# A change to a kernel

A Trainium2 kernel in Tile for eight cores. Each change is traced through the code before it is run; then its result is given, and at the end why.

## The inputs

From the reference program:

~~~python
kernel_name = 'mk_xattn_ffn_d1_seqx_r8_72af74'
~~~

The reference program's inputs, by name, type and shape, before any split over the cores:

~~~text
x: bfloat16 [4, 512, 128]
ctx_1024: bfloat16 [4, 77, 128]
L0_xattn_Wq: bfloat16 [128, 128]
L0_xattn_Wk: bfloat16 [128, 128]
L0_xattn_Wv: bfloat16 [128, 128]
L0_xattn_gru_wih: bfloat16 [384, 128]
L0_xattn_gru_whh: bfloat16 [384, 128]
L0_xattn_gru_bih: bfloat16 [384]
L0_xattn_gru_bhh: bfloat16 [384]
L0_xattn_slot_norm_w: bfloat16 [128]
L0_xattn_input_norm_w: bfloat16 [128]
L0_ffn_Wg: bfloat16 [128, 8]
L0_ffn_Wu: bfloat16 [8, 128, 256]
L0_ffn_Wd: bfloat16 [8, 256, 128]
L0_ffn_W1: bfloat16 [128, 256]
L0_ffn_W2: bfloat16 [256, 128]
~~~

## The kernel

This version passes the check below.

~~~python
import concourse.bass as bass
import concourse.tile as tile
from concourse import mybir
from concourse.libnrt import (
    PhysicalAddress,
    get_dma_mask_from_physical,
    logical_to_physical_core_id,
)
from concourse.masks import make_identity
F32 = mybir.dt.float32
BF = mybir.dt.bfloat16
ALU = mybir.AluOpType
ACTF = mybir.ActivationFunctionType
AX = mybir.AxisListType
ENG = mybir.EngineType
P = 128
D = 128
M = 77
H = 256
E = 8
SCALE = D ** -0.5
EPS_HI, EPS_LO = 9.98377799987793e-07, 1.622538547962904e-09
LN_SCALE = -0.5 * 4.852030263919617
LN_SET = "natural_log_exp_and_others"
TANH_SET = "exp_and_others"
GELU_SET = "gelu_and_others"
def input_shard_spec():
    return {
        "x": (("core_a", "core_b"), "hbm", None),
        "ctx_1024": (("core_a", "core_b"), None, None),
    }
def route(arm, rank, n, skew=False):
    base = arm.logical - arm.logical % 8
    dst = logical_to_physical_core_id(base + rank, arm.node_id_4, trn_type="TRN2")
    mask = get_dma_mask_from_physical(int(arm) % 128, dst)
    got = [e for e in range(16) if mask >> e & 1]
    got = got[-n:] if skew else got[:n]
    assert len(got) == n
    return PhysicalAddress.from_phys(dst).pnc, sum(1 << e for e in got)
def kernel(tc: tile.TileContext, ins: dict, outs: list) -> None:
    nc = tc.nc
    ins = {k: v[:] for k, v in ins.items()}
    x = ins["x"]
    ctx = ins["ctx_1024"]
    out = outs[0][:]
    V, S, G, T = nc.vector, nc.scalar, nc.gpsimd, nc.tensor
    from contextlib import ExitStack
    es = ExitStack()
    with es:
        es.enter_context(tc.manual_schedule(engines={ENG.PE, ENG.Activation, ENG.DVE, ENG.SP}))
        cst = es.enter_context(tc.sbuf_pool(name="cst", bufs=1))
        wk = es.enter_context(tc.sbuf_pool(name="wk", bufs=2))
        xt = cst.tile([P, 2, D], BF, name="xt")
        ctx_sb = cst.tile([M, D], BF, name="ctx_sb")
        wk_ = cst.tile([P, D], BF, name="wk_")
        wq_ = cst.tile([P, D], BF, name="wq_")
        wv_ = cst.tile([P, D], BF, name="wv_")
        wih = cst.tile([P, 3, D], BF, name="wih")
        whh = cst.tile([P, 3, D], BF, name="whh")
        brow = cst.tile([2, 3, D], BF, name="brow")
        bhn = cst.tile([P, 1], BF, name="bhn")
        wn0 = cst.tile([P, 1], BF, name="wn0")
        wn1 = cst.tile([P, 1], BF, name="wn1")
        wg = cst.tile([P, E], BF, name="wg")
        wu = cst.tile([P, E + 1, 2 * D], BF, name="wu")
        wd = cst.tile([P, E + 1, 2, D], BF, name="wd")
        nc.sync.dma_start(out=xt[:], in_=x[0].rearrange("(t p) d -> p t d", t=2))
        S.dma_start(out=wq_[:], in_=ins["L0_xattn_Wq"])
        nc.sync.dma_start(out=wk_[:], in_=ins["L0_xattn_Wk"])
        nc.sync.dma_start(out=wn1[:], in_=ins["L0_xattn_input_norm_w"].rearrange("(d o) -> d o", o=1))
        S.dma_start(out=ctx_sb[:], in_=ctx[0])
        nc.sync.dma_start(out=wn0[:], in_=ins["L0_xattn_slot_norm_w"].rearrange("(d o) -> d o", o=1))
        nc.sync.dma_start(out=wih[:], in_=ins["L0_xattn_gru_wih"].rearrange("(c p) d -> p c d", p=P))
        nc.sync.dma_start(out=wv_[:], in_=ins["L0_xattn_Wv"])
        nc.sync.dma_start(out=whh[:], in_=ins["L0_xattn_gru_whh"].rearrange("(c p) d -> p c d", p=P))
        nc.sync.dma_start(out=brow[0:1], in_=ins["L0_xattn_gru_bih"].rearrange("(o c d) -> o c d", o=1, c=3))
        nc.sync.dma_start(out=brow[1:2], in_=ins["L0_xattn_gru_bhh"].rearrange("(o c d) -> o c d", o=1, c=3))
        nc.sync.dma_start(out=bhn[:], in_=ins["L0_xattn_gru_bhh"][2 * D : 3 * D].rearrange("(d o) -> d o", o=1))
        nc.sync.dma_start(out=wg[:], in_=ins["L0_ffn_Wg"])
        def load_ffn():
            V.memset(wu[:, 0, 0:2], 0.0)
            nc.sync.dma_start(out=wu[:, 0:E], in_=ins["L0_ffn_Wu"].rearrange("e d f -> d e f"))
            nc.sync.dma_start(out=wu[:, E], in_=ins["L0_ffn_W1"])
            nc.sync.dma_start(out=wd[:, 0:E], in_=ins["L0_ffn_Wd"].rearrange("e (p c) d -> p e c d", c=2))
            nc.sync.dma_start(out=wd[:, E], in_=ins["L0_ffn_W2"].rearrange("(p c) d -> p c d", c=2))
        S.preload_act_table_set(LN_SET)
        idb = cst.tile([P, P], BF, name="idb")
        make_identity(nc, idb[:])
        every = [cst.tile([64, 8, 2, D], BF, name=f"every{t}") for t in range(2)]
        ones = cst.tile([P, P], BF, name="ones")
        V.memset(ones[:], 1.0)
        rcv = cst.tile([M, 6], F32, name="rcv")
        V.memset(rcv[:], 0.0)
        e1 = cst.tile([P, 2], F32, name="e1")
        V.memset(e1[:, 0:1], 1e-11)
        V.memset(e1[:, 1:2], 1e-5)
        eps6 = cst.tile([P, 1], F32, name="eps6")
        V.memset(eps6[:], 1e-6)
        lns = cst.tile([M, 1], F32, name="lns")
        V.memset(lns[:], LN_SCALE)
        invd = cst.tile([P, P], BF, name="invd")
        V.memset(invd[:], 1.0 / D)
        half = cst.tile([2, H], BF, name="half")
        V.memset(half[:], 0.5)
        onr = cst.tile([2, H], BF, name="onr")
        V.memset(onr[:], 1.0)
        cmat = cst.tile([P, P], BF, name="cmat")
        nhalf = cst.tile([P, 2], F32, name="nhalf")
        V.memset(nhalf[:], -0.5)
        epsr = cst.tile([1, P], F32, name="epsr")
        V.memset(epsr[:], 1.0)
        epl = cst.tile([2, M], BF, name="epl")
        V.memset(epl[:], EPS_LO)
        V.memset(epl[0:1], EPS_HI)
        eps2 = cst.tile([1, 2], F32, name="eps2")
        V.memset(eps2[:], 1e-6)
        epsd = cst.tile([2, D], BF, name="epsd")
        V.memset(epsd[:], 3.7103891372680664e-06)
        V.memset(epsd[0:1], 0.0031585693359375)
        snd = cst.tile([M, 6], F32, name="snd")
        for t in range(2):
            G.tensor_copy(every[t][0:1, 0, 0, 0:1], idb[0:1, 0:1])
            G.memset(every[t][:].rearrange("q r u d -> q (r u d)").bitcast(F32), 0.0)
        cc = es.enter_context(
            tc.collective(replica_groups=[list(range(8))], shared_outs=[rcv[:], every[0][:], every[1][:]], sems=8)
        )
        def swap(km, kz):
            n = 2
            for arm in tc.SwitchCoreId([ENG.Pool], n=512):
                pnc, mask = route(arm, (arm.logical % 8) ^ 1, n)
                for k in (km, kz):
                    cc.remote_dma(
                        rcv[:, k : k + 1], snd[:, k : k + 1], remote_sem=cc.sems[k],
                        pid=pnc, routing_id=arm.pa.rid, dma_engine_mask=mask,
                    )
            for k in (km, kz):
                cc.wait_inc(cc.sems[k], n, acquire=[rcv[:, k : k + 1]])
        gmat = cst.tile([P, M], BF, name="gmat")
        vw = cst.tile([M, 3 * D], BF, name="vw")
        whT = cst.tile([P, 3, D], BF, name="whT")
        wiT = cst.tile([P, 3, D], BF, name="wiT")
        bm = cst.tile([P, 3 * D], BF, name="bm")
        h16 = cst.tile([P, H], BF, name="h16")
        hhf = cst.tile([P, H], BF, name="hhf")
        xT = cst.tile([P, H], BF, name="xT")
        zh = cst.tile([P, H], BF, name="zh")
        p16 = cst.tile([P, H], BF, name="p16")
        rsc = cst.tile([M, 1], F32, name="rsc")
        rss = cst.tile([M, 1], F32, name="rss")
        ctxs = cst.tile([M, D], BF, name="ctxs")
        ctxT2 = cst.tile([P, M], BF, name="ctxT2")
        wgf = cst.tile([P, E], F32, name="wgf")
        bhh_n = cst.tile([P, 1], F32, name="bhh_n")
        sl = [slice(t * P, (t + 1) * P) for t in range(2)]
        def reorder(dst, src):
            V.tensor_copy(
                dst[:].rearrange("p (t u q) -> p t u q", t=2, u=2),
                src[:].rearrange("p (t q u) -> p t u q", t=2, u=2),
            )
        ps1_cm = tc.psum_pool(name="ps1", bufs=1)
        ps1 = ps1_cm.__enter__()
        def bank(tag, shape, dt=F32):
            return ps1.tile(shape, dt, name="ps_" + tag, tag=tag)
        wide = ones[:].rearrange("p (o d) -> p o d", o=1).broadcast_to([P, 4, P])
        def warm(n, cut=4):
            for k in range(n):
                m = cut if k == n - 1 else 4
                T.matmul(idle[:, 0:m], ones[:], wide[:, 0:m], start=True, stop=True)
        idle = bank("c", [P, 4, P])
        warm(6)
        ap = bank("r1", [P, D])
        T.matmul(ap[:], wk_[:], wq_[:], start=True, stop=True)
        st = cst.tile([P, 2, 6], F32, name="st")
        ag = cst.tile([P, 2, 2], F32, name="ag")
        for t in range(2):
            V.bn_stats(st[:, t], xt[:, t])
        for t in range(2):
            V.bn_aggr(ag[:, t], st[:, t])
        lva = cst.tile([P, 2, 2], F32, name="lva")
        vr = cst.tile([P, 2, 2], F32, name="vr")
        S.activation(lva[:, 0], ag[:, :, 1], ACTF.Ln, scale=1.0 + 1e-6, bias=e1[:, 0:1])
        S.activation(vr[:, 0], lva[:, 0], ACTF.Exp, scale=-0.5)
        aT = cst.tile([P, D], BF, name="aT")
        V.tensor_copy(aT[:], ap[:])
        wn1f = cst.tile([P, 1], F32, name="wn1f")
        V.tensor_copy(wn1f[:], wn1[:])
        ctp = bank("r0", [P, M], BF)
        T.transpose(ctp[:], ctx_sb[:], idb[0:M, 0:M])
        warm(1)
        ctxT = cst.tile([P, M], BF, name="ctxT")
        S.activation(ctxT[:], ctp[:], ACTF.Copy, scale=wn1f[:])
        gp = bank("x0", [P, M])
        T.matmul(gp[:], aT[:], ctxT[:], start=True, stop=True)
        sn = cst.tile([P, 2, D], BF, name="sn")
        snT = cst.tile([P, H], BF, name="snT")
        snp = bank("x1", [P, H], BF)
        for t in range(2):
            V.tensor_scalar(sn[:, t], xt[:, t], ag[:, t, 0:1], vr[:, 0, t : t + 1], ALU.subtract, ALU.mult)
            T.transpose(snp[:, sl[t]], sn[:, t], idb[:])
        warm(1)
        V.tensor_scalar(gmat[:], gp[:], wn0[:], None, ALU.mult)
        reorder(snT, snp)
        wTp = bank("z", [P, 3, D], BF)
        for c in range(3):
            T.transpose(wTp[:, c], wih[:, c], idb[:])
        sraw = bank("s", [M, H])
        T.matmul(sraw[:], gmat[:], snT[:], start=True, stop=True)
        warm(1)
        h0 = cst.tile([P, 2, D], BF, name="h0")
        hp = bank("b", [P, H], BF)
        junk = wk.tile([M, D], F32, name="junk")
        cms = wk.tile([M, 1], F32, name="cms")
        lrc = wk.tile([M, 1], F32, name="lrc")
        S.activation(lva[:, 1], ag[:, :, 1], ACTF.Ln, bias=e1[:, 1:2])
        S.activation(vr[:, 1], lva[:, 1], ACTF.Exp, scale=-0.5)
        S.activation(junk[:], ctx_sb[:], ACTF.Square, accum_out=cms[:])
        S.activation(lrc[:], cms[:], ACTF.Ln, scale=1.0 / D, bias=eps6[0:M])
        S.activation(rss[:], lrc[:], ACTF.Exp, scale=-0.5, bias=lns[:])
        S.activation(wiT[:, 0:2], wTp[:, 0:2], ACTF.Copy, scale=0.5)
        S.copy(wiT[:, 2], wTp[:, 2])
        S.activation(rsc[:], lrc[:], ACTF.Exp, scale=-0.5)
        for t in range(2):
            V.tensor_scalar(h0[:, t], xt[:, t], ag[:, t, 0:1], vr[:, 1, t : t + 1], ALU.subtract, ALU.mult)
        bp = bank("r1", [P, 3 * D])
        T.matmul(bp[:], wv_[:], wiT[:].rearrange("p c d -> p (c d)"), start=True, stop=True)
        for it in range(3):
            last = it == 2
            km, kz = 2 * it, 2 * it + 1
            nmx = snd[:, km : km + 1]
            zz = snd[:, kz : kz + 1]
            ee = wk.tile([M, H], BF, name="ee")
            if it == 0:
                nm0 = wk.tile([M, 1], F32, name="nm0")
                V.tensor_reduce(nm0[:], sraw[:], AX.X, ALU.max, negate=True)
                V.tensor_scalar(nmx, nm0[:], rss[:], None, ALU.mult)
                V.tensor_copy(bm[:], bp[:])
                S.activation(ee[:], sraw[:], ACTF.Exp, bias=nmx, scale=rss[:], accum_out=zz)
            else:
                lms = wk.tile([M, H], F32, name="lms")
                rsb = wk.tile([M, H], F32, name="rsb")
                ssn = wk.tile([M, H], F32, name="ssn")
                mx = wk.tile([M, 2], F32, name="mx")
                for t in range(2):
                    S.activation(lms[:, sl[t]], msb[t][:], ACTF.Ln)
                for t in range(2):
                    S.activation(rsb[:, sl[t]], lms[:, sl[t]], ACTF.Exp, scale=-0.5)
                    V.tensor_tensor_reduce(
                        ssn[:, sl[t]], sraw[:, sl[t]], rsb[:, sl[t]], 1.0, -3.0e38, ALU.mult, ALU.max, mx[:, t : t + 1]
                    )
                V.tensor_scalar(nmx, mx[:, 0:1], mx[:, 1:2], -1.0, ALU.max, ALU.mult)
                S.activation(ee[:], ssn[:], ACTF.Exp, bias=nmx, accum_out=zz)
            swap(km, kz)
            if it == 0:
                for t in range(2):
                    T.transpose(hp[:, sl[t]], h0[:, t], idb[:])
                wTp2 = bank("x0", [P, 3, D], BF)
                for c in range(3):
                    T.transpose(wTp2[:, c], whh[:, c], idb[:])
                warm(2)
                vp = bank("r0", [M, 3 * D])
                T.matmul(vp[:], ctxT[:], bm[:], start=True, stop=True)
            dm = wk.tile([M, 1], F32, name="dm")
            ff = wk.tile([M, 1], F32, name="ff")
            V.tensor_scalar(dm[:], nmx, rcv[:, km : km + 1], 80.0, ALU.subtract, ALU.min)
            S.activation(ff[:], dm[:], ACTF.Exp)
            if it == 0:
                reorder(h16, hp)
                S.activation(vw[:], vp[:], ACTF.Copy, scale=rsc[:])
            zhp = bank("z", [P, 2, H])
            zp, hnp = zhp[:, 0], zhp[:, 1]
            xps, rps = [None, None], [None, None]
            def reset_bias(t):
                rps[t] = bank(f"r{t}", [P, P])
                T.matmul(rps[t][:], brow[:, 0], half[:, 0:P], start=True, stop=False)
            def reset_state(t):
                T.matmul(rps[t][:], whT[:, 0], h16[:, sl[t]], start=False, stop=True)
            def new_bias(t):
                xps[t] = bank(f"x{t}", [P, P])
                T.matmul(xps[t][:], brow[0:1, 2], onr[0:1, 0:P], start=True, stop=True)
            def update_bias():
                T.matmul(zp, brow[:, 1], half[:], start=True, stop=True, skip_group_check=True)
            def update_state():
                T.matmul(zp, whT[:, 1], h16[:], start=False, stop=True, skip_group_check=True)
            def new_half():
                for t in range(2):
                    T.matmul(xps[t][:], idb[:], hns[:, sl[t]], start=False, stop=True, skip_group_check=True)
            def new_state():
                T.matmul(hnp, whT[:, 2], h16[:], start=it > 0, stop=True, skip_group_check=True)
            rpb = bank("b", [P, 2 * P])
            rp = rpb[:, 0:2]
            def sums_floor():
                T.matmul(rp, epsr[:], eps2[:], start=True, stop=True)
            if it == 0:
                update_bias()
                new_bias(1)
                reset_bias(1)
                sums_floor()
            else:
                new_state()
                update_bias()
                update_state()
                new_bias(0)
                new_bias(1)
                for t in range(2):
                    reset_bias(t)
                    reset_state(t)
                warm(4)
                sums_floor()
            hns = wk.tile([P, H], BF, name="hns")
            if it > 0:
                V.tensor_scalar(hhf[:], h16[:], 0.5, None, ALU.mult)
            S.preload_act_table_set(TANH_SET)
            zt = wk.tile([M, 1], F32, name="zt")
            V.scalar_tensor_tensor(zt[:], rcv[:, kz : kz + 1], ff[:], zz, ALU.mult, ALU.add)
            w16 = wk.tile([M, 1], BF, name="w16")
            with nc.allow_low_precision(reason="matmul operand"):
                V.reciprocal(w16[:], zt[:])
            if it == 0:
                V.tensor_scalar(whT[:], wTp2[:], 0.5, None, ALU.mult)
                load_ffn()
                V.tensor_scalar(bhh_n[:], bhn[:], 0.5, None, ALU.mult)
            for t in range(2):
                T.matmul(rp[:, t : t + 1], ee[:, sl[t]], w16[:], start=False, stop=True, skip_group_check=True)
            if it == 0:
                update_state()
                reset_state(1)
            else:
                warm(1)
            vwz = wk.tile([M, 3 * D], BF, name="vwz")
            if it > 0:
                V.tensor_scalar(vwz[:], vw[:], w16[:], None, ALU.mult)
            rr = wk.tile([P, 2], BF, name="rr")
            with nc.allow_low_precision(reason="matmul operand"):
                V.reciprocal(rr[:], rp)
            if it == 0:
                V.tensor_scalar(vwz[:], vw[:], w16[:], None, ALU.mult)
                V.tensor_scalar(ctxs[:], ctx_sb[:], rss[:], None, ALU.mult)
            else:
                V.tensor_scalar(hns[:], hnp, bhh_n[:], None, ALU.add)
            rrb = [rpb[0:M, P : 2 * P], bank("s", [M, P])[:]]
            for t in range(2):
                T.matmul(rrb[t], rr[:, t : t + 1].broadcast_to([P, M]), idb[:], start=True, stop=True, skip_group_check=True)
            if it == 0:
                reset_bias(0)
                reset_state(0)
                new_state()
            else:
                warm(2, cut=3)
            pp = wk.tile([M, H], BF, name="pp")
            tr = wk.tile([P, H], BF, name="tr")
            t1 = wk.tile([P, H], BF, name="t1")
            nn = wk.tile([P, H], BF, name="nn")
            tz = wk.tile([P, H], BF, name="tz")
            def new_update(t):
                T.matmul(xps[t][:], vwz[:, 2 * D : 3 * D], pp[:, sl[t]], start=False, stop=True, skip_group_check=True)
            for t in range(2):
                V.tensor_tensor(pp[:, sl[t]], ee[:, sl[t]], rrb[t], ALU.mult)
                T.matmul(rps[t][:], vwz[:, 0:D], pp[:, sl[t]], start=False, stop=True, skip_group_check=True)
                if it > 0:
                    new_update(t)
            if it == 0:
                new_bias(0)
                for t in range(2):
                    new_update(t)
            if it == 0:
                V.tensor_scalar(hns[:], hnp, bhh_n[:], None, ALU.add)
            T.matmul(zp, vwz[:, D : 2 * D], pp[:], start=False, stop=True, skip_group_check=True)
            new_half()
            for t in range(2):
                S.activation(tr[:, sl[t]], rps[t][:], ACTF.Tanh)
                V.tensor_tensor(t1[:, sl[t]], tr[:, sl[t]], hns[:, sl[t]], ALU.mult)
            if it == 0:
                ctp2 = bank("r1", [P, M], BF)
                T.transpose(ctp2[:], ctxs[:], idb[0:M, 0:M])
                V.tensor_scalar(hhf[:], h16[:], 0.5, None, ALU.mult)
                V.tensor_scalar(ctxT2[:], ctp2[:], wn1f[:], None, ALU.mult)
            for t in range(2):
                T.matmul(xps[t][:], idb[:], t1[:, sl[t]], start=False, stop=True, skip_group_check=True)
            if last:
                x2t = [bank("s", [P, D]), bank("b", [P, D])]
                for t in range(2):
                    T.matmul(x2t[t][:], onr[:, 0:P], epsd[:], start=True, stop=False)
                for t in range(2):
                    T.matmul(x2t[t][:], xT[:, sl[t]], cmat[:], start=False, stop=False)
            if it == 0:
                gp2 = bank("r0", [P, M])
                T.matmul(gp2[:], aT[:], ctxT2[:], start=True, stop=True)
            if it == 1:
                xp = bank("r0", [P, H], BF)
                for t in range(2):
                    T.transpose(xp[:, sl[t]], xt[:, t], idb[:])
            if not last:
                msb = [bank("b", [M, P]), bank("r1", [M, P])]
                for t in range(2):
                    T.matmul(msb[t][:], epl[:], onr[:, 0:P], start=True, stop=False)
            if not last:
                warm(3)
            S.activation(tz[:], zp, ACTF.Tanh)
            for t in range(2):
                S.activation(nn[:, sl[t]], xps[t][:], ACTF.Tanh)
            zc = wk.tile([P, H], BF, name="zc")
            V.tensor_scalar(zc[:], tz[:], -0.5, 0.5, ALU.mult, ALU.add)
            if not last:
                V.scalar_tensor_tensor(zh[:], tz[:], 1.0, hhf[:], ALU.add, ALU.mult)
                S.preload_act_table_set(LN_SET)
                sq = wk.tile([P, H], BF, name="sq")
                sraw = bank("s", [M, H])
                V.tensor_tensor(p16[:, sl[0]], nn[:, sl[0]], zc[:, sl[0]], ALU.mult)
                V.tensor_tensor(p16[:, sl[1]], nn[:, sl[1]], zc[:, sl[1]], ALU.mult)
                for t in range(2):
                    V.tensor_tensor(h16[:, sl[t]], p16[:, sl[t]], zh[:, sl[t]], ALU.add)
                for t in range(2):
                    V.tensor_tensor(sq[:, sl[t]], h16[:, sl[t]], h16[:, sl[t]], ALU.mult)
                    T.matmul(msb[t][:], invd[:, 0:M], sq[:, sl[t]], start=False, stop=True)
                if it == 0:
                    V.tensor_scalar(gmat[:], gp2[:], wn0[:], None, ALU.mult)
                T.matmul(sraw[:], gmat[:], h16[:], start=True, stop=True)
                if it == 1:
                    reorder(xT, xp)
                if it == 0:
                    V.tensor_scalar(cmat[:], idb[:], 1.0 / D, None, ALU.subtract)
                    V.tensor_copy(wgf[:], wg[:])
        y16 = [cst.tile([P, D], BF, name=f"y16_{t}") for t in range(2)]
        xh16 = cst.tile([P, H], BF, name="xh16")
        x2f = cst.tile([P, H], F32, name="x2f")
        sq2 = cst.tile([P, D], BF, name="sq2")
        vs2 = cst.tile([P, 2], F32, name="vs2")
        rs2 = cst.tile([P, 2], F32, name="rs2")
        rs16 = cst.tile([P, 2], BF, name="rs16")
        cw = cst.tile([P, 2, E], F32, name="cw")
        x2c = [bank("r0", [P, P]), bank("r1", [P, P])]
        def center(t, src, done=False):
            T.matmul(x2t[t][:], src[:, sl[t]], cmat[:], start=False, stop=done)
            T.matmul(x2c[t][:], cmat[:], src[:, sl[t]], start=False, stop=done)
        for t in range(2):
            T.matmul(x2c[t][:], cmat[:], xT[:, sl[t]], start=True, stop=False)
        for t in range(2):
            V.scalar_tensor_tensor(zh[:, sl[t]], tz[:, sl[t]], 1.0, hhf[:, sl[t]], ALU.add, ALU.mult)
            V.tensor_tensor(p16[:, sl[t]], nn[:, sl[t]], zc[:, sl[t]], ALU.mult)
            center(t, zh)
            center(t, p16, done=True)
        warm(1)
        for t in range(2):
            S.activation(sq2[:], x2t[t][:], ACTF.Square, scale=D ** -0.5, accum_out=vs2[:, t : t + 1])
            G.tensor_tensor(rs16[:, t : t + 1], vs2[:, t : t + 1], nhalf[:, 0:1], ALU.pow)
        S.preload_act_table_set(GELU_SET)
        for t in range(2):
            V.tensor_copy(x2f[:, sl[t]], x2c[t][:])
        lg = [bank("z", [P, E]), bank("s", [P, E])]
        m8 = cst.tile([P, 2, 8], F32, name="m8")
        ms = cst.tile([P, 2], F32, name="ms")
        ga = cst.tile([P, 2, E], F32, name="ga")
        th = cst.tile([P, 2, E], F32, name="th")
        mk = cst.tile([P, 2, E], F32, name="mk")
        rb2 = [bank("x0", [P, P]), bank("x1", [P, P])]
        for t in range(2):
            T.matmul(lg[t][:], x2f[:, sl[t]], wgf[:], start=True, stop=True)
            T.matmul(rb2[t][:], rs16[:, t : t + 1].broadcast_to([P, P]), idb[:], start=True, stop=True)
            if t == 0:
                warm(1)
        hl = cst.tile([P, H], BF, name="hl")
        res = cst.tile([P, H], BF, name="res")
        V.tensor_tensor(hl[:], p16[:], zh[:], ALU.add)
        V.tensor_tensor(res[:], hl[:], xT[:], ALU.add)
        def norm(t):
            V.tensor_tensor(xh16[:, sl[t]], x2f[:, sl[t]], rb2[t][:], ALU.mult)
        def middle(t):
            V.tensor_scalar(ms[:, t : t + 1], m8[:, t, 0:1], m8[:, t, 1:2], -0.5, ALU.add, ALU.mult)
        V.max(m8[:, 0], lg[0][:])
        norm(0)
        V.max(m8[:, 1], lg[1][:])
        middle(0)
        norm(1)
        middle(1)
        V.tensor_copy(rs2[:], rs16[:])
        for t in range(2):
            V.tensor_scalar(ga[:, t], lg[t][:], ms[:, t : t + 1], rs2[:, t : t + 1], ALU.add, ALU.mult)
        for t in range(2):
            V.tensor_scalar(mk[:, t], lg[t][:], m8[:, t, 1:2], 0.5, ALU.is_ge, ALU.mult)
        ps1_cm.__exit__(None, None, None)
        groups = [
            [(0, E)], [(0, 0), (0, 1)], [(0, 2), (1, E)], [(0, 3), (0, 4)], [(0, 5), (0, 6)],
            [(0, 7), (1, 0)], [(1, 1), (1, 2)], [(1, 3), (1, 4)], [(1, 5), (1, 6)], [(1, 7)],
        ]
        with (
            tc.psum_pool(name="ps6", bufs=1, reuse_waits="tile") as ps6,
            tc.psum_pool(name="ps4", bufs=3, reuse_waits="tile") as ps4,
            tc.psum_pool(name="ps5", bufs=4, reuse_waits="tile") as ps5,
        ):
            accs = [[None, None], [None, None]]
            def sum_tile():
                return wk.tile([P, D], F32, name="acc", bufs=24)
            quad = wk.tile([P, 2, D], BF, name="quad")
            extra = sum_tile()
            pairs = ((0, 3), (0, 5), (1, 1), (1, 3), (1, 5))
            ges, wys, late = {}, {}, []
            total = ps6.tile([P, D], F32, name="total")
            def up(g):
                n = len(groups[g])
                hp = ps4.tile([P, 4, P], F32, name="hpre")
                for i, (t, e) in enumerate(groups[g]):
                    for c in range(2):
                        T.matmul(hp[:, 2 * i + c], wu[:, e, c::2], xh16[:, sl[t]], start=True, stop=True)
                ge = wk.tile([P, 4, P], BF, name="ge", bufs=5)
                S.activation(ge[:, 0 : 2 * n], hp[:, 0 : 2 * n], ACTF.Gelu)
                ges[g] = ge
            def into(yp, g, i, e, start, stop):
                for c in range(2):
                    T.matmul(yp, ges[g][:, 2 * i + c], wd[:, e, c], start=start and c == 0, stop=stop and c == 1)
            def down(g):
                t0, e0 = groups[g][0]
                paired = (t0, e0) in pairs
                spare = g + 2 >= len(groups)
                if spare:
                    y2 = ps4.tile([P, 4, P], F32, name="hpre")
                elif paired:
                    y2 = ps5.tile([P, 2, D], F32, name="yp")
                for i, (t, e) in enumerate(groups[g]):
                    if e == E:
                        yp = total[:] if t == 1 else ps5.tile([P, D], F32, name="yp")[:]
                        into(yp, g, i, e, True, False)
                        T.matmul(yp, res[:, sl[t]], idb[:], start=False, stop=True)
                        if t == 0:
                            accs[t][0] = sum_tile()[:]
                            V.tensor_copy(accs[t][0], yp)
                        continue
                    yp = y2[:, i] if paired or spare else ps5.tile([P, D], F32, name="yp")[:]
                    into(yp, g, i, e, True, True)
                    if paired:
                        continue
                    k = 0
                    src, dst = accs[t][k], sum_tile()[:]
                    accs[t][k] = dst
                    if src is None:
                        late.append((dst, yp, cw[:, t, e : e + 1]))
                    else:
                        V.scalar_tensor_tensor(dst, yp, cw[:, t, e : e + 1], src, ALU.mult, ALU.add)
                    if (t, e) == (0, 7):
                        V.tensor_tensor(quad[:], wys[g - 2][:], wys[g - 1][:], ALU.add)
                        G.tensor_tensor(extra[:], quad[:, 0], quad[:, 1], ALU.add)
                if paired:
                    wy = wk.tile([P, 2, D], BF, name=f"wy{t0}", bufs=3)
                    if (t0, e0) == (1, 5):
                        for i in range(2):
                            S.activation(wy[:, i], y2[:, i], ACTF.Copy, scale=cw[:, 1, e0 + i : e0 + i + 1])
                    else:
                        V.tensor_tensor(
                            wy[:], y2[:],
                            cw[:, t0, e0 : e0 + 2].rearrange("p (e o) -> p e o", o=1).broadcast_to([P, 2, D]), ALU.mult,
                        )
                    wys[g] = wy
            def add_pair(g):
                if g in wys and groups[g][0][0] == 1:
                    for i in range(2):
                        T.matmul(total[:], idb[:], wys[g][:, i], start=False, stop=True, skip_group_check=True)
            def finish():
                for arm in tc.SwitchCoreId([ENG.Pool], n=512):
                    me = arm.logical % 8
                    pnc, mask = route(arm, 0, 8, skew=me % 2 == 1)
                    for t in range(2):
                        for u in range(2):
                            cc.remote_dma(
                                every[t][:, me, u], y16[t][u * 64 : u * 64 + 64],
                                remote_sem=cc.sems[6 + t],
                                pid=pnc, routing_id=arm.pa.rid, dma_engine_mask=mask,
                            )
                    if me == 0:
                        for k in range(2):
                            cc.wait_inc(cc.sems[6 + k], 128, acquire=[every[k][:]])
                od = out.rearrange("b (h t q u) d -> q (b h) t (u d)", h=2, t=2, u=2)
                for k in range(2):
                    nc.sync.dma_start(out=od[:, :, k], in_=every[k][:].rearrange("q r u d -> q r (u d)"))
            up(0)
            up(1)
            up(2)
            S.activation(th[:], ga[:], ACTF.Tanh)
            V.scalar_tensor_tensor(cw[:], th[:], 1.0, mk[:], ALU.add, ALU.mult)
            for g in range(len(groups)):
                if g + 3 < len(groups):
                    up(g + 3)
                down(g)
                if g == 7:
                    for dst, yp, w in late:
                        S.activation(dst, yp, ACTF.Copy, scale=w)
                    V.tensor_tensor(y16[0][:], extra[:], accs[0][0], ALU.add)
            for g in range(len(groups)):
                add_pair(g)
            V.tensor_tensor(y16[1][:], accs[1][0], total[:], ALU.add)
            finish()
~~~

## The check

Each version is built for the chip and then run in the instruction-level simulator with its race detector on. The run must end, and the outputs must be finite and agree with the reference within bounds. A version can fail by a data race, a semaphore race, a deadlock, NaN or inf, wrong values, a read of memory that it has not written, or a refusal by the build. The simulator fills memory that was never written with NaN and refuses most reads of bytes that still belong to an earlier tile. Tile gives a tile its slot at its first write; tiles of one tag take their slots in the order in which the code first writes them, while other ready work may be reordered; a deadlock over slots is found when the kernel is built.

## Change 1, to the kernel above

~~~diff
--- before.py
+++ after.py
@@ -199,7 +199,9 @@
             T.transpose(snp[:, sl[t]], sn[:, t], idb[:])
         warm(1)
         V.tensor_scalar(gmat[:], gp[:], wn0[:], None, ALU.mult)
-        reorder(snT, snp)
+        V.tensor_copy(
+            snT[:, sl[1]].rearrange("p (u q) -> p u q", u=2), snp[:, sl[1]].rearrange("p (q u) -> p u q", u=2)
+        )
         wTp = bank("z", [P, 3, D], BF)
         for c in range(3):
             T.transpose(wTp[:, c], wih[:, c], idb[:])
@@ -213,6 +215,7 @@
         lrc = wk.tile([M, 1], F32, name="lrc")
         S.activation(lva[:, 1], ag[:, :, 1], ACTF.Ln, bias=e1[:, 1:2])
         S.activation(vr[:, 1], lva[:, 1], ACTF.Exp, scale=-0.5)
+        S.copy(snT[:, sl[0]].rearrange("p (u q) -> p u q", u=2), snp[:, sl[0]].rearrange("p (q u) -> p u q", u=2))
         S.activation(junk[:], ctx_sb[:], ACTF.Square, accum_out=cms[:])
         S.activation(lrc[:], cms[:], ACTF.Ln, scale=1.0 / D, bias=eps6[0:M])
         S.activation(rss[:], lrc[:], ACTF.Exp, scale=-0.5, bias=lns[:])
~~~

### Trace

1. The diff, hunk by hunk.
 - Hunk 1 removes `reorder(snT, snp)`, which wrote all 256 columns of `snT`. It adds one `V.tensor_copy` into `snT[:, sl[1]]` (columns 128 to 255) from `snp[:, sl[1]]`. `snp` is bf16 [128, 256] in PSUM tag "x1".
 - Hunk 2 adds one `S.copy` into `snT[:, sl[0]]` (columns 0 to 127) from `snp[:, sl[0]]`. It stands after the Exp that writes `vr[:, 1]` and before the Square with `accum_out=cms[:]`.
 - No tag, shape, semaphore or pool changes.

2. Is the permutation preserved? The removed helper views the destination as `(t u q)` and the source as `(t q u)` with t = 2, u = 2, so q = 64. Destination column 128t + 64u + q takes source column 128t + 2q + u. The new half views have 128 columns and u = 2, so q = 64 again. For t = 1, destination 128 takes source 128, 129 takes 130, 192 takes 129 and 255 takes 255. For t = 0 the same map holds without the 128 offset. Both halves together give what `reorder` gave, so the indices close.

3. Are the operands legal? VectorE reads bf16 PSUM and writes bf16 SBUF, as the old copy did. For ScalarE, the Trainium skill's PSUM page allows a read of any dtype at a multiple of its element size, and the source step of 2 elements keeps that alignment. The output is SBUF, so the 4-byte rule for PSUM writes does not apply. Partitions come from dim 0 on both sides. Legal.

4. Can the two reads of `snp` collide? VectorE and ScalarE now both read bank "x1", and the PSUM page counts read against read in one bank and quadrant as a collision. Tile serialises same-bank accesses by two engines within a tensor, so the ScalarE read waits for the VectorE one. The tag's next tile is `xps[1]`, from `new_bias(1)` in `it == 0`, traced after both reads; its first write must wait for the release of `snp`. That closes.

5. Who writes `snT` before its first read? The lines between the hunks are unchanged:
 `wTp = bank("z", [P, 3, D], BF)`, three transposes, `sraw = bank("s", [M, H])`, then
 `T.matmul(sraw[:], gmat[:], snT[:], start=True, stop=True)`.
 This matmul streams all 256 columns of `snT`. The writes traced before it are only the `V.tensor_copy` into columns 128 to 255. `S.copy` into columns 0 to 127 is traced later, after `warm(1)`, the tiles `h0` to `lrc`, and two activations.

6. Could the engines still run the copy first, since ScalarE is a separate queue? Tile records dependencies from accesses as they are traced. The matmul finds a RAW edge to the VectorE copy and none to a writer of columns 0 to 127. The later `S.copy` overwrites bytes that the matmul reads, so it gets a WAR edge and waits for the matmul. The order is therefore fixed the wrong way: the read comes first on every schedule. No race is left, and no cycle either, because the matmul needs only `gmat`, the second half of `snT` and its PSUM slot.

7. Might columns 0 to 127 hold something finite anyway? `snT = cst.tile([P, H], BF, name="snT")` is a tile of its own name in a pool with `bufs=1`, and `cst` stays open for the whole kernel. No memset touches it, and no earlier line writes it. There is no previous trip: this block runs once before `for it in range(3)`. Its bytes are unwritten, hence NaN in the simulator.

8. What would follow from it? Columns 0 to 127 of `sraw` would be NaN for all 77 partitions. In `it == 0`, `V.tensor_reduce(nm0[:], sraw[:], AX.X, ALU.max, negate=True)` and the Exp with `accum_out=zz` read all 256 columns, so the bad values would enter the softmax and the `swap`. Later `sraw` tiles read `h16`, not `snT`, so the late copy feeds no reader at all.

9. Does ScalarE's new neighbour matter? `S.copy` sits between an Exp and a Square and uses disjoint tiles; the Trainium skill's ScalarE page lists copy as filler present in every table set. Nothing further fails there.

10. Weighing: the map, operands, bank order and slots hold. The certain fault is the `sraw` matmul reading `snT[:, 0:128]` before any instruction has written it, with the later copy ordered behind that read. The forecast is a failure by a read of never-written memory at this matmul; NaN in the scores is its consequence and the nearest alternative label.

Verdict before the run: it reads memory that it has not written, or goes out of bounds (chance of passing: 2 in 100).

### Result

The version read memory that it had not written, or went out of bounds.

~~~text
concourse.bass_interp.WorkerFailure: Worker process crashed during simulation: 1 (exit code 1), 2 (exit code 1), 3 (exit code 1), 4 (exit code 1), 5 (exit code 1), 6 (exit code 1), 7 (exit code 1), 8 (exit code 1)
Worker 1 raised RuntimeError: Attempt to read data for sbuf tensor snT_225 (id: 62) accessed memory that's partially uninitialized
(The other workers' errors are in this exception's `raised`, and on stderr.)
~~~

## Trying a fix

Steps 5 and 6 found this fault: `snT` in the message is the tile whose columns 0 to 127 the `sraw` matmul reads before the later-traced `S.copy` writes them. The repair must trace that ScalarE copy before the matmul; next to the VectorE half is the plain place.

~~~diff
--- before.py
+++ after.py
@@ -203,4 +203,5 @@
             snT[:, sl[1]].rearrange("p (u q) -> p u q", u=2), snp[:, sl[1]].rearrange("p (q u) -> p u q", u=2)
         )
+        S.copy(snT[:, sl[0]].rearrange("p (u q) -> p u q", u=2), snp[:, sl[0]].rearrange("p (q u) -> p u q", u=2))
         wTp = bank("z", [P, 3, D], BF)
         for c in range(3):
@@ -216,5 +217,4 @@
         S.activation(lva[:, 1], ag[:, :, 1], ACTF.Ln, bias=e1[:, 1:2])
         S.activation(vr[:, 1], lva[:, 1], ACTF.Exp, scale=-0.5)
-        S.copy(snT[:, sl[0]].rearrange("p (u q) -> p u q", u=2), snp[:, sl[0]].rearrange("p (q u) -> p u q", u=2))
         S.activation(junk[:], ctx_sb[:], ACTF.Square, accum_out=cms[:])
         S.activation(lrc[:], cms[:], ACTF.Ln, scale=1.0 / D, bias=eps6[0:M])
~~~

Both halves of `snT` are now written in trace order before the matmul, so it waits for both engines and all 256 columns are defined. The split and its ScalarE half stay. The moved copy needs `snp`, written by transposes already traced, and waits for the VectorE read of it, which is traced before it too, so no cycle arises. Both reads of bank "x1" precede its reuse by `xps[1]` and are kept apart by Tile. No space or count changes. The small remaining risk is a fault hidden behind this one. Chance of passing: 95 in 100.

The patched version passed the check.

The pass confirms that tracing both halves of `snT` before the `sraw` matmul closes the fault; the patched version was not run on a chip. This cures it and keeps the split. `S.copy` now stands ahead of the Ln and Exp that write `vr[:, 1]`, so on ScalarE they no longer go before it. Another place is just before the `V.tensor_copy`, still ahead of the matmul. The two hunks were run only together.

## Why change 1 failed

In Tile, dependencies follow the history of accesses as traced: a read waits for the writes traced before it, and a write traced after it waits for the read. ScalarE's separate queue cannot reverse that. Before the change, `reorder` filled both halves ahead of the matmul.

A chip would be harmed too: the order is fixed by the code, so half of the scores of `it == 0` would be computed from leftover SBUF bytes (not run).

The trace in hindsight. The forecast of the failure was right, and steps 5 to 7 decided it. Step 8's "NaN for all 77 partitions" was not observed, because the simulator stopped at the read. Step 4's bank order is not settled by the failing result; the patched version keeps both engines reading `snp`, VectorE traced first, and it passed with the race detector on. Steps 2 and 3 are supported by that pass in the simulator only.

To carry over. When one full write of a tile is split between two engines, check that each part is traced before the first reader of that part's bytes, since Tile turns a write traced after the read into one that waits for it.
